# A change to a kernel

A Trainium2 kernel in raw Bass. Each change is traced through the code before it is run; then its result is given, and at the end why.

## The inputs

The reference program's inputs, by name, type and shape:

~~~text
L0_attn_x: float32 [1, 1024, 256]
L0_attn_wq: float32 [256, 256]
L0_attn_wk: float32 [256, 256]
L0_attn_wv: float32 [256, 256]
L0_attn_wo: float32 [256, 256]
L0_ffn_gate_weight: float32 [64, 256]
L0_ffn_w_gate: float32 [64, 256, 96]
L0_ffn_w_up: float32 [64, 256, 96]
L0_ffn_w_down: float32 [64, 96, 256]
~~~

## The kernel

This version passes the check below. Parts that the changes do not touch are left out, as marked.

~~~python
from contextlib import ExitStack
import concourse.bass as bass
from concourse import mybir
F32 = mybir.dt.float32
F32R = mybir.dt.float32r
BF16 = mybir.dt.bfloat16
I32 = mybir.dt.int32
U32 = mybir.dt.uint32
ALU = mybir.AluOpType
ACT = mybir.ActivationFunctionType
AX = mybir.AxisListType
P = 128
N = 1024
D = 256
NT = N // P
DC = D // P
H = 16
DK = D // H
HG = 4
G = H // HG
VW = 32
VC = 20
E = 64
K = 8
I = 96
W_ROW = DC * 2 * I
EXTRA = 32
EXTRA_BITS = 5
CAP = P + EXTRA
EG = 4
NG = E // EG
XR = 272
ID, SLOT_AT = D, D + K
XROWS = N * K + 2 * P
SPILL_UNITS = 2 * P
TURN = 21
SPILL_TURNS = 3
BIG = float(1 << 20)
SLOT_BASE = float(1 << 14)
GBUFS = 4
MASKED = -1.0e30
TAKEN = -3.0e38
EPS = 1e-5
LN_BATCHES = (0, 2, 5, NT)
BOUNDED = "the table is made of experts clamped to E - 1"
B_BANKS, PV_BANK, A_BANKS = (0, 1, 2), 3, (5, 6, 7)
RING, GU_BANKS, EXTRA_BANK = (0, 1, 2), (5, 3), 7
HALF = N // 2
CT = NT // 2
SLOTS = 3
STEPS = [(0, kt) for kt in reversed(range(CT))] + [(1, kt) for kt in reversed(range(NT))]
NS = len(STEPS)
MAXIMA_AT = ((-1, NS, 68), (0, CT, 176), (0, NS, 296), (1, NS, 464), (2, NS, 576))
SUMS_FROM = 16
OUT_START, LAST_OUT = 14, 36
NEG_LAG = 2
STAGE_DMAS = 5
BEFORE_EXPERTS = 2
def a_units(i):
    if i < CT:
        low, width = [], (i + 1) * P
    else:
        low, width = [((j,), 0, HALF, False) for j in range(HG)], (i + 1 - CT) * P
    heads = min(HG, HALF // width)
    return low + [(tuple(range(j, j + heads)), HALF if i >= CT else 0, width, True) for j in range(0, HG, heads)]
def queries(step):
    half, kt = STEPS[step]
    return max(kt * P, half * HALF), (half + 1) * HALF
def attention_order():
    stream = []
    for g in range(G):
        tiles = list(reversed(range(CT))) + list(reversed(range(CT, NT)))
        for n, i in enumerate(tiles):
            units = a_units(i)
            for u, (heads, _, width, _) in enumerate(units):
                stream.append((len(heads) * width // P, [("max", g, i, u)]))
                if u == min(NEG_LAG, len(units) - 1) and n == CT:
                    stream.append((0, [("neg", g, 0)]))
                if u == min(NEG_LAG, len(units) - 1) and n == 0 and g > 0:
                    stream.append((0, [("neg", g - 1, 1)]))
        if g == G - 1:
# ... lines 82 to 85 left out
    for g in range(-1, G + 1):
        for step in range(NS):
            for j in range(HG):
                here = at[(g, step, j)] = []
                if (step, j) == (7, HG - 1) and 0 <= g < G:
                    here += [("post", g, 0)]
                if (step, j) == (3, HG - 1) and g >= 1:
                    here += [("post", g - 1, 1)]
                if (g, step, j) == (1, 5, 3):
# ... lines 95 to 103 left out
                for (at_0, units_0), (at_1, units_1) in zip([((-1, 0), 0)] + marks, marks):
                    if at_0 < now <= at_1 or (at_0[1] == NS and (at_0[0] + 1, 0) < now <= at_1):
                        first = at_0[1] if at_0[0] == at_1[0] else 0
                        span = sum(weight[first:at_1[1]]) * HG
                        done = sum(weight[first:step]) * HG + weight[step] * (j + 1)
                        share = units_0 + (units_1 - units_0) * done // span
                        break
                while stream and (taken < share or stream[0][0] == 0):
                    work, units = stream.pop(0)
                    taken += work
                    here += units
    return at
def ring_order():
    order = [("x", 0, 0), ("x", 0, 1)]
    for n in range(NG):
        for p in range(2):
            order += [("x", n + 1, p)] if n + 1 < NG else []
            order += [("y", n, p)]
    return order
def build(nc, x, cos, sin, w_in, w_out, w_gu, w_down, out):
    ctx = ExitStack()
    with ctx:
        def sb(name, shape, dt=F32):
            return ctx.enter_context(nc.sbuf_tensor(name, shape, dt))
        def sem(name):
            return ctx.enter_context(nc.semaphore(name))
        def dram(name, shape, dt=F32):
            return nc.dram_tensor(name, shape, dt).ap()
        WIN = 3 * D + E
        LUMP = 2 * P
# ... lines 134 to 142 left out
        ident_b = sb("ident_b", [P, P], BF16)
        ones_b = sb("ones_b", [P, P], BF16)
        zero_b = sb("zero_b", [P, P], BF16)
        before_b = sb("before_b", [P, P], BF16)
        base_b = sb("base_b", [P, P], BF16)
        mask_kq = sb("mask_kq", [P, P], BF16)
        fill_b = sb("fill_b", [P, 512], BF16)
        zero = sb("zero", [P, 512])
        part = sb("part", [P, 1])
# ... lines 152 to 155 left out
        minus_half = sb("minus_half", [P, NT])
        v_aug = sb("v_aug", [P, NT, H, VC])
        mx = sb("mx", [P, 2, 2, HG, CT])
        mx_low = sb("mx_low", [P, 2, HG, CT])
        neg_hi = sb("neg_hi", [HG * CT, 2, 2, P], F32R)
        neg_lo = sb("neg_lo", [HG * CT, 2, 2, P], F32R)
        att_raw = sb("att_raw", [P, N])
        rec = sb("rec", [P, 4, HG])
        att = sb("att", [P, NT, D])
# ... lines 165 to 196 left out
        table_gi = sb("table_gi", [1, SPILL_UNITS, 3], I32)
        chosen_before = att_flat[:, 0:NT * E // 2].bitcast(BF16).rearrange("p (t e) -> p t e", e=E)
        attT_first = rows_sb[:, 0:N]
        attT = rows_sb[:, N:2 * N]
        front = ExitStack()
        def front_sb(name, shape, dt=F32):
            return front.enter_context(nc.sbuf_tensor(name, shape, dt))
# ... lines 204 to 210 left out
        front.close()
        probs = sb("probs", [P, 2, HG, HALF])
        g_second = sb("gate_up_second", [P, EG * W_ROW])
        d_second = sb("down_second", [P, EG * D])
# ... lines 215 to 226 left out
        slot1 = [second.enter_context(nc.sbuf_tensor(name, [P, 2, HG, HALF], F32R)) for name in ("qz1", "kz1")]
# ... lines 228 to 236 left out
        def hidden_part(n):
            return work[0:I, h_at + n * h_size:h_at + (n + 1) * h_size].rearrange("p (e n) -> p e n", e=2)
# ... lines 239 to 244 left out
        part_hi = third.enter_context(nc.sbuf_tensor("part_hi", [P, 2, 4, LUMP], F32R))
        part_lo = third.enter_context(nc.sbuf_tensor("part_lo", [P, 2, 4, LUMP], F32R))
# ... lines 247 to 250 left out
        ps = ctx.enter_context(nc.psum_tensor("ps", [P, 8, 512], F32))
# ... lines 252 to 257 left out
        s_vchain = sem("vector_chain")
# ... lines 259 to 278 left out
        s_ap = sem("a_unit_made")
# ... lines 280 to 286 left out
        s_acc = sem("att_out")
# ... lines 288 to 346 left out
        CONSTS = 11
        SPILL_LOADS = 16 * 3 * EG
        CLEARS = (4, 4, 2)
# ... lines 350 to 358 left out
        def a_bank(unit):
            return ps[:, A_BANKS[a_no[unit] % len(A_BANKS)], :]
        def b_no(g, step, j):
            return (g * NS + step) * HG + j
        def head_rows(tile, g, j, tile_no, rows_):
            c, t = divmod(tile_no, CT)
            return tile[g % SLOTS][0:rows_, c, j, t * P:(t + 1) * P]
        def ring_bank(kind, n, p):
            return ps[:, RING[ring_no[(kind, n, p)] % len(RING)], :]
        def wait_ring(eng, kind, n, p):
            turn = ring_no[(kind, n, p)] - len(RING)
            if turn >= 0:
                was, m, q = ring[turn]
                eng.wait_ge(s_Xe[q], m + 1) if was == "x" else eng.wait_ge(s_ye, 2 * m + q + 1)
        def gate_up_banks(p):
            return ps[0:I, GU_BANKS[p]:GU_BANKS[p] + 2, :]
        def token_half(tile, c, row=64):
            return tile[row:P, c, :, :].rearrange("p h n -> p (h n)")
        def loop_groups(eng, more, body):
            with eng.Fori(1, SPILL_TURNS + 1) as turn:
                with eng.If(turn <= more):
                    with eng.Fori(0, TURN) as u:
                        body(turn * TURN + u + (1 - TURN))
        def load_more(eng):
            return eng.value_load(steps_i[0:1, 0:1], min_val=0, max_val=SPILL_TURNS)
# ... lines 384 to 394 left out
            def store_parts(m):
                for w, (tile, ready) in enumerate(((part_hi, s_hi), (part_lo, s_lo))):
                    sp.wait_ge(ready, 2 * m + 2)
                    sp.dma_start(qk_parts[:, w, :].rearrange("(b p) n -> p b n", p=P)[:, :, m * LUMP:(m + 1) * LUMP],
                                 tile[:, m % 2, :, :].bitcast(F32)).then_inc(s_parts[m % 2], 16)
# ... lines 400 to 412 left out
            def place_negmax(g, c):
                sp.wait_ge(s_neg, neg_order.index((g, c)) + 1)
                for r, src in ((96, neg_hi), (97, neg_lo)):
                    sp.dma_start(qz[g % SLOTS][r:r + 1, c, :, :].bitcast(F32).rearrange("o h (i q) -> o (h i) q", q=P),
                                 src[:, g % 2, c, :].bitcast(F32)).then_inc(s_negd[g % SLOTS][c], 16)
# ... lines 418 to 428 left out
            def load_gate_up(n):
                sp.dma_start(wgu[n % 2], w_gu[n].rearrange("p e w -> p (e w)")).then_inc(s_wg[n % 2], 16)
            def load_down(n):
                sp.dma_start(wdn[n % 2][0:I, :], w_down[n].rearrange("i e d -> i (e d)")).then_inc(s_wd[n % 2], 16)
            def registers(table, top):
                _, v = nc.values_load_multi_w_load_instructions(
                    table, engines=[mybir.EngineType.SP], min_val=0, max_val=top,
                    skip_runtime_bounds_check_because=BOUNDED)
                return v
            def load_rows(n):
                b = n % 2
                at = registers(first_i[0:1, n * EG:(n + 1) * EG], N * K)
                for e in range(EG):
                    sp.dma_start(xe[b][:, e, :], xd[bass.ds(at[e], P), :]).then_inc(s_xm[b], 16)
                for e in range(EG):
                    sp.dma_start(xe[b][e * EXTRA:(e + 1) * EXTRA, EG, :],
                                 xd[bass.ds(at[e] + P, EXTRA), :]).then_inc(s_xx[b], 16)
# ... lines 446 to 501 left out
            def spill_group(s):
                sp.wait_ge(s_ssc, s * 16)
                sp.dma_start(drop_now[:, :], drop_spill[:, bass.ds(s, 1), :].rearrange("p s a -> p (s a)")).then_inc(s_spill, 16)
                load_spill(s)
# ... lines 506 to 526 left out
        def _(pool):
            chained = [0]
            def link(ins):
                chained[0] += 1
                ins.then_inc(s_pchain, 1)
                pool.wait_ge(s_pchain, chained[0])
# ... lines 533 to 537 left out
            def spare_keys(b, w):
                pool.memset(token_half(kz[b], w, 0).bitcast(F32), 1.0).then_inc(s_clear[b], 1)
            spare_keys(0, 0)
            for n, (lo, hi) in enumerate(zip(LN_BATCHES, LN_BATCHES[1:])):
                pool.wait_ge(s_var, hi)
                pool.tensor_tensor(rstd[:, lo:hi], var_eps[:, lo:hi], minus_half[:, lo:hi], ALU.pow).then_inc(s_rstd, 1)
                if n == 0:
                    spare_keys(0, 1)
                    pool.memset(ones[:, :], 1.0).then_inc(s_ones, 1)
            def constants(n):
                if n == 0:
                    link(pool.memset(ident_b[:, :], 0.0))
                    pool.affine_select(out=ident_b[:, :], in_=ident_b[:, :], compare_op=ALU.not_equal, fill=1.0, base=0,
                                       pattern=[[-1, P]], channel_multiplier=1).then_inc(s_const, 1)
                    pool.memset(ones_b[:, :], 1.0).then_inc(s_const, 1)
                    pool.memset(zero_b[:, :], 0.0).then_inc(s_const, 1)
                if n == 0:
                    pool.memset(chosen_before[:, 0, :], 0.0).then_inc(s_before, 1)
                if n == 1:
                    link(pool.memset(base_b[:, :], 0.0))
                    pool.affine_select(out=base_b[:, :], in_=base_b[:, :], compare_op=ALU.not_equal, fill=SLOT_BASE, base=0,
                                       pattern=[[-1, P]], channel_multiplier=1).then_inc(s_const, 1)
                    link(pool.memset(before_b[:, :], 1.0))
                    pool.affine_select(out=before_b[:, :], in_=before_b[:, :], compare_op=ALU.is_gt, fill=0.0, base=0,
                                       pattern=[[1, P]], channel_multiplier=-1).then_inc(s_const, 1)
                if n == 2:
# ... lines 564 to 566 left out
                if n == 3:
                    pool.memset(fill_b[:, :], 0.0).then_inc(s_const, 1)
                if n == 4:
                    pool.iota(part[:, :], [[0, 1]], base=0, channel_multiplier=1,
                              allow_small_or_imprecise_dtypes=True).then_inc(s_const, 1)
                    pool.iota(part_i[:, 0:1], [[0, 1]], base=0, channel_multiplier=1).then_inc(s_const, 1)
                    pool.iota(unit_at[:, :], [[EXTRA, SPILL_UNITS]], base=0, channel_multiplier=0,
                              allow_small_or_imprecise_dtypes=True).then_inc(s_const, 1)
                if n == 6:
                    link(pool.memset(rows[:, :, D:XR], 0.0))
                    pool.iota(rows[:, :, ID], [[P * K, NT]], base=0, channel_multiplier=K,
                              allow_small_or_imprecise_dtypes=True).then_inc(s_pad, 1)
                if n == 5 and VC > DK + 1:
                    link(pool.memset(v_aug[:, :, :, DK + 1:VC], 0.0))
                if n == 5:
                    pool.memset(v_aug[:, :, :, DK:DK + 1], 1.0).then_inc(s_const, 1)
            def add_choices(t):
                pool.wait_ge(s_chosen, t)
                pool.wait_ge(s_before, t)
                pool.tensor_tensor(chosen_before[:, t, :], chosen_before[:, t - 1, :], chosen[:, t - 1, :],
                                   ALU.add).then_inc(s_before, 1)
            for t in range(NT):
# ... lines 589 to 607 left out
            def scatter(source, at, signal):
                pool.indirect_dma_start(yd[:, :], bass.IndirectOffsetOnAxis(ap=at, axis=0), source, None,
                                        bounds_check=N * K - 1, oob_is_err=False).then_inc(signal, 16)
            for n in range(NG):
                b = n % 2
# ... lines 613 to 619 left out
            def spill_group(s):
                pool.wait_ge(s_sye, s + 1)
                pool.sem_inc(s_sbeg, 1)
                scatter(yx_sb[0], dst[:, 0, EG:EG + 1], s_ssc)
# ... lines 624 to 628 left out
        def _(act):
            act.dma_start(cos_sb[:, :, :], cos).then_inc(s_rope_tab, 16)
            act.dma_start(sin_sb[:, :, :], sin).then_inc(s_rope_tab, 16)
            act.wait_ge(s_zero, 1)
            def zeros(lo, hi, n):
                return zero[lo:hi, :].rearrange("p (a n) -> p a n", a=1).to_broadcast([hi - lo, n, 512])
            act.dma_start(xd[N * K:XROWS, :].rearrange("(a p) d -> p a d", p=P),
                          zero[:, 0:XR].rearrange("p (a n) -> p a n", a=1).to_broadcast([P, 2, XR])).then_inc(s_filled, 16)
            def spare_queries(b, w):
                act.activation(token_half(qz[b], w).rearrange("p (a n) -> p a n", n=512), zeros(64, P, HG),
                               ACT.Copy).then_inc(s_clear[b], 1)
            spare_queries(0, 0)
            spare_queries(0, 1)
            def xT_out(t):
                act.wait_ge(s_xT, t + 1)
                act.activation(xnT[:, :, t * P:(t + 1) * P],
                               ps[:, t % 2, 0:DC * P].rearrange("p (c n) -> p c n", n=P), ACT.Copy).then_inc(s_xTe, 1)
            def v_out(t):
                act.wait_ge(s_projv, t + 1)
                bank = ps[:, 4 + t % 2, :]
                act.activation(logits[:, t, :], bank[:, D:D + E], ACT.Copy)
                act.activation(v_aug[:, t, :, 0:DK], bank[:, 0:D].rearrange("p (h c) -> p h c", c=DK),
                               ACT.Copy).then_inc(s_vlog, 1)
            def hi_out(t):
                m = t // 2
                act.wait_ge(s_qkT, t + 1)
                if m >= 2:
                    act.wait_ge(s_parts[m % 2], 32 * (m // 2))
                act.activation(part_hi[:, m % 2, :, t % 2 * P:(t % 2 + 1) * P],
                               ps[:, 6 + t % 2, :].rearrange("p (b n) -> p b n", n=P), ACT.Copy).then_inc(s_hi, 1)
            xT_out(0)
            for t in range(NT):
# ... lines 661 to 666 left out
            spare_queries(1, 0)
            spare_queries(1, 1)
            for b in range(2):
                act.wait_ge(s_parts[b], 64)
            for w in range(2):
                act.activation(token_half(qz[2], w).rearrange("p (a n) -> p a n", n=512), zeros(64, P, HG), ACT.Copy)
                act.activation(token_half(kz[2], w).rearrange("p (a n) -> p a n", n=512), zeros(64, P, HG),
                               ACT.Copy, bias=1.0).then_inc(s_clear[2], 1)
            def exps(g, step, j):
                if (g, step) > (0, 1):
                    act.wait_ge(s_pv, g * NS + step - 1)
                lo, hi = queries(step)
                n = b_no(g, step, j)
                act.wait_ge(s_bp, n + 1)
                act.activation(probs[:, step % 2, j, lo % HALF:HALF],
                               ps[:, B_BANKS[n % len(B_BANKS)], lo % HALF:HALF],
                               ACT.Exp, scale=DK ** -0.5).then_inc(s_be, 1)
            def att_out(g, q):
                act.wait_ge(s_pv, g * NS + (CT, NS)[q])
                if g >= 1:
                    act.wait_ge(s_ap, a_no[("post", g - 1, q)] + 1)
                act.activation(att_raw[:, q * HALF:(q + 1) * HALF], ps[:, PV_BANK + q, :], ACT.Copy).then_inc(s_acc, 1)
            def tanh(n, p, width):
                act.wait_ge(s_gu, n * 2 + p + 1)
                act.activation(th[p][:, :, 0:width], gate_up_banks(p)[:, :, 0:width], ACT.Tanh,
                               scale=0.5).then_inc(s_th, 1)
            def xT_pair(n):
                act.wait_ge(s_X, n * 2 + 1)
                if n >= 2:
                    act.wait_ge(s_gu, 2 * n - 3)
                act.activation(xT[n % 2][:, 0:2, :, 0:P],
                               ring_bank("x", n, 0).rearrange("p (e c n) -> p e c n", e=2, c=DC),
                               ACT.Copy).then_inc(s_Xe[0], 1)
            def result(n, p):
                b = n % 2
                act.wait_ge(s_dn, n * 2 + p + 1)
                if p == 0 and n >= 2:
                    act.wait_ge(s_ysc[b], 16 * (EG + 1) * (n // 2))
                bank = ring_bank("y", n, p)
                for e in range(2):
                    i = 2 * p + e
                    last = act.activation(y_sb[b][:, i * D:(i + 1) * D], bank[:, e * D:(e + 1) * D], ACT.Copy)
                last.then_inc(s_ye, 1)
            def spare_result(n):
                act.wait_ge(s_dnx, n + 1)
                act.activation(yx_sb[n % 2], ps[:, EXTRA_BANK, D:2 * D], ACT.Copy).then_inc(s_yxe, 1)
            def spill_group(s):
                act.wait_ge(s_sgu, s + 1)
                act.activation(spill_th, ps[0:I, GU_BANKS[0], 0:2 * EG * EXTRA].rearrange("p (e w n) -> p e w n", e=EG, w=2)
                               [:, :, 0, :], ACT.Tanh, scale=0.5).then_inc(s_sth, 1)
                act.wait_ge(s_sdn, s + 1)
                act.wait_ge(s_sdst, s + 1)
                if isinstance(s, int):
                    act.wait_ge(s_ysc[0], 16 * (EG + 1) * NG // 2)
                else:
                    act.wait_ge(s_ssc, s * 16)
                act.activation(yx_sb[0], ps[:, EXTRA_BANK, D:2 * D], ACT.Copy).then_inc(s_sye, 1)
            def experts():
                xT_pair(0)
                for n in range(NG):
                    if n == 1:
                        act.wait_ge(s_d, 1)
                        act.activation(logits[:, :, :], logits[:, :, :], ACT.Exp).then_inc(s_e, 1)
                    tanh(n, 0, CAP)
                    tanh(n, 1, CAP)
                    if n + 1 < NG:
                        xT_pair(n + 1)
                    result(n, 0)
                    result(n, 1)
                    spare_result(n)
                spill_group(0)
                act.wait_ge(s_table, 2)
                more = load_more(act)
                loop_groups(act, more, spill_group)
            for g in range(G):
                if g == BEFORE_EXPERTS:
                    att_out(g - 1, 1)
                    experts()
                for step in range(NS):
                    for j in range(HG):
                        exps(g, step, j)
                    if step == 1 and g > 0 and g != BEFORE_EXPERTS:
                        att_out(g - 1, 1)
                    if step == CT + 1:
                        att_out(g, 0)
            att_out(G - 1, 1)
            act.wait_ge(s_aT, 1)
            act.activation(attT[:, HALF:N], ps[:, 0, :], ACT.Copy).then_inc(s_aTe, 1)
        @block.tensor
        def _(pe):
            def x_transpose(t):
                pe.wait_ge(s_xn, t + 1)
                if t >= 2:
                    pe.wait_ge(s_xTe, t - 1)
                for c in range(DC):
                    last = pe.transpose(ps[:, t % 2, c * P:(c + 1) * P], rows[:, t, c * P:(c + 1) * P], ident[:, :])
                last.then_inc(s_xT, 1)
            def project(t):
                pe.wait_ge(s_xTe, t + 1)
                if t >= 2:
                    pe.wait_ge(s_rope, 3 * (t - 1))
                for c in range(DC):
                    last = pe.matmul(ps[:, 2 + t % 2, 0:2 * D], xnT[:, c, t * P:(t + 1) * P],
                                     w_in_sb[:, c, 0:2 * D], start=(c == 0), stop=(c == DC - 1))
                last.then_inc(s_proj, 1)
            def project_v(t):
                if t >= 2:
                    pe.wait_ge(s_vlog, t - 1)
                for c in range(DC):
                    last = pe.matmul(ps[:, 4 + t % 2, 0:WIN - 2 * D], xnT[:, c, t * P:(t + 1) * P],
                                     w_in_sb[:, c, 2 * D:WIN], start=(c == 0), stop=(c == DC - 1))
                last.then_inc(s_projv, 1)
            def qk_transpose(t):
                pe.wait_ge(s_rot, t + 1)
                if t >= 2:
                    pe.wait_ge(s_lo, t - 1)
                for b in range(4):
                    last = pe.transpose(ps[:, 6 + t % 2, b * P:(b + 1) * P], qk_rot[:, t % 2, b * P:(b + 1) * P],
                                        ident[:, :])
                last.then_inc(s_qkT, 1)
            pe.wait_ge(s_ident, 1)
            x_transpose(0)
            pe.wait_ge(s_wqk, 16)
            for t in range(NT):
                if t + 1 < NT:
                    x_transpose(t + 1)
                project(t)
                if t == 0:
                    pe.wait_ge(s_wload, 32)
                if t >= 1:
                    qk_transpose(t - 1)
                project_v(t)
            qk_transpose(NT - 1)
            pe.wait_ge(s_const, CONSTS)
            def counts():
                pe.wait_ge(s_chosen, NT)
                pe.wait_ge(s_before, NT)
                everywhere = chosen[:, :, :].rearrange("p t e -> p (t e)")
                pe.matmul(ps[:, 3, 0:E], ones_b[:, :], chosen_before[:, NT - 1, :], start=True, stop=False)
                pe.matmul(ps[:, 3, 0:E], ones_b[:, :], chosen[:, NT - 1, :], start=False, stop=True)
                pe.matmul(ps[:, 4, :], before_b[:, :], everywhere, start=True, stop=False)
                pe.matmul(ps[:, 4, :], base_b[:, :], everywhere, start=False, stop=False)
                pe.matmul(ps[:, 4, :], ones_b[:, :], chosen_before[:, :, :].rearrange("p t e -> p (t e)"),
                          start=False, stop=True).then_inc(s_cnt, 1)
            counts()
            pe.wait_ge(s_lo, NT)
            def a_free(unit):
                n = a_no[unit]
                if n >= len(A_BANKS):
                    pe.wait_ge(s_ad, n - len(A_BANKS) + 1)
                return a_bank(unit)
            def max_scores(g, i, u):
                heads, lo, width, diagonal = a_units(i)[u]
                if u == 0:
                    for c in range(1 if i < CT else 2):
                        pe.wait_ge(s_staged[g % SLOTS][c], 16 * STAGE_DMAS * (g // SLOTS + 1))
                    pe.wait_ge(s_clear[g % SLOTS], CLEARS[g % SLOTS])
                bank = a_free(("max", g, i, u))
                for n, j in enumerate(heads):
                    last = pe.matmul(bank[:, n * width:(n + 1) * width], head_rows(qz, g, j, i, 96),
                                     kz[g % SLOTS][0:96, lo // HALF, j, 0:width], start=True, stop=True,
                                     skip_group_check=True)
                    if diagonal:
                        last = pe.matmul(bank[:, (n + 1) * width - P:(n + 1) * width], mask_kq[:, :], ident_b[:, :],
                                         start=False, stop=True, skip_group_check=True)
                last.then_inc(s_ap, 1)
            def neg_transpose(g, c):
                bank = a_free(("neg", g, c))
                if c == 1:
                    pe.wait_ge(s_mx, g + 1)
                else:
                    pe.wait_ge(s_ad, a_no[("max", g, 0, 0)] + 1)
                pe.transpose(bank[0:HG * CT, 0:P], mx[:, g % 2, c, :, :].rearrange("p h i -> p (h i)"),
                             ident[:, :]).then_inc(s_ap, 1)
            def scores(g, step, j):
                half, kt = STEPS[step]
                lo, hi = queries(step)
                n = b_no(g, step, j)
                if n >= len(B_BANKS):
                    pe.wait_ge(s_be, n - len(B_BANKS) + 1)
                a = lo % HALF
                bank = ps[:, B_BANKS[n % len(B_BANKS)], :]
                last = pe.matmul(bank[:, a:HALF], head_rows(kz, g, j, kt, P), qz[g % SLOTS][:, half, j, a:HALF],
                                 start=True, stop=True, skip_group_check=True)
                if lo == kt * P:
                    last = pe.matmul(bank[:, a:a + P], ident_b[:, :], mask_kq[:, :], start=False, stop=True,
                                     skip_group_check=True)
                last.then_inc(s_bp, 1)
            def pv(g, step):
                half, kt = STEPS[step]
                lo, hi = queries(step)
                pe.wait_ge(s_be, b_no(g, step, HG - 1) + 1)
                if step in (0, CT):
                    if g >= 1:
                        pe.wait_ge(s_acc, 2 * (g - 1) + half + 1)
                    pe.matmul(ps[:, PV_BANK + half, :], zero_b[:, :], fill_b[:, :], start=True, stop=True)
                for j in range(HG):
                    last = pe.matmul(ps[VW * j:VW * j + VC, PV_BANK + half, lo % HALF:HALF],
                                     v_aug[:, kt, g * HG + j, :], probs[:, step % 2, j, lo % HALF:HALF],
                                     start=False, stop=True, skip_group_check=True)
                last.then_inc(s_pv, 1)
            def post(g, q):
                bank = a_free(("post", g, q))
                pe.wait_ge(s_acc, 2 * g + q + 1)
                for t in range(4):
                    last = pe.transpose(bank[:, t * P:(t + 1) * P], att_raw[:, (4 * q + t) * P:(4 * q + t + 1) * P],
                                        ident[:, :])
                last.then_inc(s_ap, 1)
            def spread_columns(q):
                bank = a_free(("table", q))
                pe.wait_ge(s_ones, 1)
                pe.wait_ge(s_spread, 1)
                lo, hi = ((0, 2 * SPILL_UNITS), (2 * SPILL_UNITS, 3 * SPILL_UNITS))[q]
                pe.matmul(bank[:, 0:hi - lo], ones[:, :], spread[:, lo:hi], start=True, stop=True).then_inc(s_ap, 1)
            def att_transpose(c, t):
                bank = a_free(("att", c, t))
                pe.wait_ge(s_att, (4, 2 * G - 1)[c])
                pe.transpose(bank[:, 0:P], att[:, t, c * P:(c + 1) * P], ident[:, :]).then_inc(s_ap, 1)
            def out_part(c, t):
                bank = a_free(("out", c, t))
                pe.wait_ge(s_ad, a_no[("att", c, t)] + 1)
                pe.matmul(bank[:, 0:D], (attT_first, attT)[c][:, t * P:(t + 1) * P], w_out_sb[:, c, :],
                          start=True, stop=True).then_inc(s_ap, 1)
            def transpose_pair(n, p):
                if p == 0:
                    pe.wait_ge(s_xm[n % 2], 16 * EG * (n // 2 + 1))
                wait_ring(pe, "x", n, p)
                bank = ring_bank("x", n, p)
                for e in range(2):
                    for c in range(DC):
                        last = pe.transpose(bank[:, (2 * e + c) * P:(2 * e + c + 1) * P],
                                            xe[n % 2][:, 2 * p + e, c * P:(c + 1) * P], ident[:, :])
                last.then_inc(s_X, 1)
            def transpose_spare(n):
                pe.wait_ge(s_xx[n % 2], 16 * EG * (n // 2 + 1))
                if n >= 2:
                    pe.wait_ge(s_yxe, n - 1)
                for c in range(DC):
                    last = pe.transpose(ps[:, EXTRA_BANK, c * P:(c + 1) * P],
                                        xe[n % 2][:, EG, c * P:(c + 1) * P], ident[:, :])
                last.then_inc(s_Xx, 1)
# ... lines 908 to 923 left out
            def down(n, p):
                pe.wait_ge(s_h, n * 2 + p + 1)
                wait_ring(pe, "y", n, p)
                bank = ring_bank("y", n, p)
                for e in range(2):
                    last = pe.matmul(bank[:, e * D:(e + 1) * D], hh[p][:, e, 0:P],
                                     wdn[n % 2][0:I, (2 * p + e) * D:(2 * p + e + 1) * D], start=True, stop=True)
                last.then_inc(s_dn, 1)
            def spare_down(n):
                pe.wait_ge(s_Xxe, min(n + 2, NG))
                for e in range(EG):
                    last = pe.matmul(ps[EXTRA * e:EXTRA * (e + 1), EXTRA_BANK, D:2 * D], hh[e // 2][:, e % 2, P:CAP],
                                     wdn[n % 2][0:I, e * D:(e + 1) * D], start=True, stop=True, skip_group_check=True)
                last.then_inc(s_dnx, 1)
            def spill_group(s):
# ... lines 939 to 949 left out
                for e in range(EG):
                    for w in range(2):
                        at_bank = (2 * e + w) * EXTRA
                        for c in range(DC):
                            at = e * W_ROW + (2 * c + w) * I
                            last = pe.matmul(ps[0:I, GU_BANKS[0], at_bank:at_bank + EXTRA], wgu[0][:, at:at + I],
                                             xT[0][:, e, c, P:CAP], start=(c == 0), stop=(c == DC - 1),
                                             skip_group_check=True)
                last.then_inc(s_sgu, 1)
                pe.wait_ge(s_sh, s + 1)
                for e in range(EG):
                    last = pe.matmul(ps[EXTRA * e:EXTRA * (e + 1), EXTRA_BANK, D:2 * D], spill_h[:, e, :],
                                     wdn[0][0:I, e * D:(e + 1) * D], start=True, stop=True, skip_group_check=True)
                last.then_inc(s_sdn, 1)
            def experts():
# ... lines 965 to 967 left out
                transpose_spare(0)
                pe.wait_ge(s_acc, 2 * BEFORE_EXPERTS)
                for n in range(NG):
                    gate_up(n, 0)
# ... lines 972 to 989 left out
            for g in range(-1, G + 1):
                if g == BEFORE_EXPERTS:
                    pv(g - 1, NS - 1)
                    experts()
                for step in range(NS):
                    half, kt = STEPS[step]
                    if step in (0, CT) and 0 <= g < G:
                        pe.wait_ge(s_negd[g % SLOTS][half], 32 * (g // SLOTS + 1))
                    if step == 0 and g == 0:
                        pe.wait_ge(s_smap, 1)
                    for j in range(HG):
                        if 0 <= g < G:
                            scores(g, step, j)
                        for kind, *what in a_at[(g, step, j)]:
                            make[kind](*what)
                        if j == 1 and 0 <= g < G and step >= 1:
                            pv(g, step - 1)
                        if j == 1 and g >= 1 and g != BEFORE_EXPERTS and step == 0:
                            pv(g - 1, NS - 1)
            pe.wait_ge(s_att, 2 * G)
# ... lines 1010 to 1013 left out
            for m in range(CT // 2):
                for t in (2 * m, 2 * m + 1):
                    last = pe.matmul(ps[:, 1 + m, t % 2 * D:(t % 2 + 1) * D], attT[:, (CT + t) * P:(CT + t + 1) * P],
                                     w_out_sb[:, 1, :], start=True, stop=True)
                last.then_inc(s_op, 1)
        @block.vector
        def _(dve):
            chained = [0]
            def link(ins):
                chained[0] += 1
                ins.then_inc(s_vchain, 1)
                dve.wait_ge(s_vchain, chained[0])
            def measure(t):
                dve.wait_ge(s_x[t], 16)
                link(dve.bn_stats(stats[:, t, :], x_sb[:, t, :]))
                link(dve.bn_aggr(moments[:, t, :], stats[:, t, :]))
                dve.tensor_scalar(var_eps[:, t:t + 1], moments[:, t, 1:2], EPS, None, ALU.add).then_inc(s_var, 1)
            def normalise(t):
                dve.wait_ge(s_rstd, sum(t >= border for border in LN_BATCHES))
                dve.tensor_scalar(rows[:, t, 0:D], x_sb[:, t, :], moments[:, t, 0:1], rstd[:, t:t + 1],
                                  ALU.subtract, ALU.mult).then_inc(s_xn, 1)
# ... lines 1035 to 1040 left out
                def table(tab):
                    return tab[:, t, :].rearrange("p (a c) -> p a c", a=1).to_broadcast([P, heads, DK])
# ... lines 1043 to 1047 left out
            def lo_out(t):
                m = t // 2
                dve.wait_ge(s_hi, t + 1)
                if m >= 2:
                    dve.wait_ge(s_parts[m % 2], 32 * (m // 2))
                here = slice(t % 2 * P, (t % 2 + 1) * P)
                dve.tensor_tensor(part_lo[:, m % 2, :, here], ps[:, 6 + t % 2, :].rearrange("p (b n) -> p b n", n=P),
                                  part_hi[:, m % 2, :, here].bitcast(F32), ALU.subtract).then_inc(s_lo, 1)
            def top(t):
                dve.wait_ge(s_vlog, t + 1)
                dve.max(top_v[:, t, :], logits[:, t, :]).then_inc(s_top, 1)
            def replace(t):
                dve.wait_ge(s_top, t + 1)
                dve.match_replace(slot_map[:, t, :], top_v[:, t, :], logits[:, t, :], TAKEN).then_inc(s_rep, 1)
            def choose(t):
                dve.wait_ge(s_rep, t + 1)
                dve.tensor_tensor(chosen[:, t, :], slot_map[:, t, :], logits[:, t, :], ALU.not_equal).then_inc(s_chosen, 1)
# ... lines 1065 to 1071 left out
            for t in range(NT):
                rotate(t)
                if t + LN_BATCHES[1] + 1 < NT:
                    normalise(t + LN_BATCHES[1] + 1)
                if t >= 2:
                    choose(t - 2)
                if t >= 1:
                    top(t - 1)
                    lo_out(t - 1)
                    replace(t - 1)
            top(NT - 1)
            choose(NT - 2)
            replace(NT - 1)
            choose(NT - 1)
            lo_out(NT - 1)
            def by_expert(vector):
                return vector[:, :].rearrange("p (a e) -> p a e", a=1).to_broadcast([P, NT, E])
            dve.wait_ge(s_const, CONSTS)
            def count_and_map():
                dve.wait_ge(s_cnt, 1)
                dve.wait_ge(s_ones, 1)
                counted = ps[:, 4, :].rearrange("p (t e) -> p t e", e=E)
                link(dve.tensor_copy(cnt[:, :], ps[:, 3, 0:E]))
                link(dve.tensor_tensor_scan(c_end[:, :], ones[:, 0:E], cnt[:, :], 0.0, ALU.mult, ALU.add))
                link(dve.scalar_tensor_tensor(first_row[:, :], c_end[:, :], 1.0, cnt[:, :], ALU.add, ALU.subtract))
                link(dve.tensor_tensor(slot_map[:, :, :], counted, by_expert(first_row), ALU.add))
                dve.sem_inc(s_smap, 1)
                dve.wait_ge(s_pad, 1)
                for t in range(NT):
                    dve.max(slot_f[:, t, :], slot_map[:, t, :]).then_inc(s_slotf, 1)
                    dve.max(rows[:, t, SLOT_AT:SLOT_AT + K], slot_map[:, t, :]).then_inc(s_row, 1)
                    dve.wait_ge(s_slotf, t + 1)
                    dve.tensor_scalar(slot_i[:, t, :], slot_f[:, t, :], -1.0 - SLOT_BASE, None, ALU.add).then_inc(s_sloti, 1)
            count_and_map()
            def differences():
                dve.tensor_tensor(logits[:, :, :], logits[:, :, :], top_v[:, :, 0:1].to_broadcast([P, NT, E]),
                                  ALU.subtract).then_inc(s_d, 1)
            def weights():
                dve.wait_ge(s_e, 1)
                link(dve.tensor_tensor(logits[:, :, :], logits[:, :, :], chosen[:, :, :], ALU.mult))
                link(dve.tensor_reduce(top_s[:, :], logits[:, :, :], AX.X, ALU.add))
                link(dve.reciprocal(top_r[:, :], top_s[:, :]))
            def weights_of_rank(k, part):
                if part == 0:
                    link(dve.tensor_tensor(same, slot_map[:, :, :], slot_f[:, :, k:k + 1].to_broadcast([P, NT, E]),
                                           ALU.is_equal))
                    link(dve.tensor_tensor(same, same, logits[:, :, :], ALU.mult))
                else:
                    link(dve.tensor_reduce(w_now[:, :], same, AX.X, ALU.add))
                    link(dve.scalar_tensor_tensor(w_rank[:, :, k], w_now[:, :], 0.5, top_r[:, :], ALU.mult, ALU.mult))
# ... lines 1122 to 1154 left out
            def spill_units():
                link(dve.tensor_tensor(picked, vectors[:, :, :], ident[:, 0:E].rearrange("p (a e) -> p a e", a=1)
                                       .to_broadcast([P, 4, E]), ALU.mult))
                link(dve.tensor_reduce(columns[:, :], picked, AX.X, ALU.add))
                link(dve.tensor_scalar(rest, unit_at[:, :], columns[:, 1:2], None, ALU.is_ge))
                link(dve.scalar_tensor_tensor(inside, unit_at[:, :], columns[:, 0:1], rest, ALU.is_ge, ALU.subtract))
                for a, column in enumerate((part[:, 0:1], columns[:, 2:3], columns[:, 3:4])):
                    last = dve.tensor_scalar(spread[:, a * SPILL_UNITS:(a + 1) * SPILL_UNITS], inside, column, None, ALU.mult)
                last.then_inc(s_spread, 1)
# ... lines 1164 to 1186 left out
            def use_max(g, i, u):
                unit = ("max", g, i, u)
                heads, _, width, diagonal = a_units(i)[u]
                bank = a_bank(unit)[:, 0:len(heads) * width].rearrange("p (h n) -> p h n", n=width)
                here = slice(heads[0], heads[-1] + 1)
                dve.wait_ge(s_ap, a_no[unit] + 1)
                best = mx[:, g % 2, i // CT, here, i % CT] if diagonal else mx_low[:, g % 2, here, i % CT]
                dve.tensor_reduce(best, bank, AX.X, ALU.max).then_inc(s_ad, 1)
                if i == CT and u == len(a_units(i)) - 1:
                    dve.wait_ge(s_ad, a_no[unit] + 1)
                    dve.tensor_tensor(mx[:, g % 2, 1, :, :], mx[:, g % 2, 1, :, :], mx_low[:, g % 2, :, :],
                                      ALU.max).then_inc(s_mx, 1)
            def use_neg(g, c):
                unit = ("neg", g, c)
                dve.wait_ge(s_ap, a_no[unit] + 1)
                if g >= 2:
                    dve.wait_ge(s_negd[g - 2][c], 32)
                bank = a_bank(unit)[0:HG * CT, 0:P]
                link(dve.tensor_scalar(neg_hi[:, g % 2, c, :], bank, -1.0, None, ALU.mult))
                dve.scalar_tensor_tensor(neg_lo[:, g % 2, c, :], bank, -1.0, neg_hi[:, g % 2, c, :].bitcast(F32),
                                         ALU.mult, ALU.subtract).then_inc(s_neg, 1)
                dve.wait_ge(s_neg, neg_order.index((g, c)) + 1)
                dve.sem_inc(s_ad, 1)
            def use_post(g, q):
                unit = ("post", g, q)
                dve.wait_ge(s_ap, a_no[unit] + 1)
                bank = a_bank(unit).rearrange("p (t h c) -> p t h c", h=HG, c=VW)
                link(dve.reciprocal(rec[:, :, :].rearrange("p t (h a) -> p t h a", a=1), bank[:, :, :, DK:DK + 1]))
                dve.tensor_tensor(
                    att[:, 4 * q:4 * q + 4, g * HG * DK:(g + 1) * HG * DK].rearrange("p t (h c) -> p t h c", c=DK),
                    bank[:, :, :, 0:DK],
                    rec[:, :, :].rearrange("p t (h a) -> p t h a", a=1).to_broadcast([P, 4, HG, DK]),
                    ALU.mult).then_inc(s_att, 1)
                dve.wait_ge(s_att, 2 * g + q + 1)
                dve.sem_inc(s_ad, 1)
            summed, projected = [0], {}
            def use_att(c, t):
                unit = ("att", c, t)
                if (c, t) == (0, 0):
                    dve.wait_ge(s_scat, 16 * NT * K)
                dve.wait_ge(s_ap, a_no[unit] + 1)
                dve.tensor_copy((attT_first, attT)[c][:, t * P:(t + 1) * P], a_bank(unit)[:, 0:P]).then_inc(s_ad, 1)
            def use_out(c, t):
                unit = ("out", c, t)
                dve.wait_ge(s_ap, a_no[unit] + 1)
                if summed[0]:
                    dve.wait_ge(s_rsum, summed[0])
                projected[t] = a_no[unit] + 1
                dve.tensor_tensor(x_sb[:, t, :], a_bank(unit)[:, 0:D], x_sb[:, t, :], ALU.add).then_inc(s_ad, 1)
            def hidden(n, p):
                dve.wait_ge(s_th, n * 2 + p + 1)
                if n >= 1:
                    dve.wait_ge(s_dn, 2 * n + p - 1)
                    dve.wait_ge(s_dnx, n)
                bank = gate_up_banks(p)
                dve.scalar_tensor_tensor(sg[p][:, :, :], th[p][:, :, :], 1.0, bank[:, :, 0:CAP],
                                         ALU.add, ALU.mult).then_inc(s_sg, 1)
                dve.wait_ge(s_sg, n * 2 + p + 1)
                dve.tensor_tensor(hh[p][:, :, :], sg[p][:, :, :], bank[:, :, CAP:2 * CAP], ALU.mult).then_inc(s_h, 1)
            def xT_pair(n):
                dve.wait_ge(s_X, n * 2 + 2)
                if n >= 2:
                    dve.wait_ge(s_gu, 2 * n - 2)
                dve.tensor_copy(xT[n % 2][:, 2:4, :, 0:P], ring_bank("x", n, 1)
                                .rearrange("p (e c n) -> p e c n", e=2, c=DC)).then_inc(s_Xe[1], 1)
            def xT_spare(n):
                dve.wait_ge(s_Xx, n + 1)
                if n >= 2:
                    dve.wait_ge(s_gu, 2 * n - 2)
                dve.tensor_copy(xT[n % 2][:, :, :, P:CAP].rearrange("p e c n -> p c e n"),
                                ps[:, EXTRA_BANK, 0:D].rearrange("p (c e n) -> p c e n", c=DC, e=EG)).then_inc(s_Xxe, 1)
            def address(n):
                if n == 0:
                    dve.wait_ge(s_drop, 2 * (EG + 1))
                dve.wait_ge(s_xm[n % 2], 16 * EG * (n // 2 + 1))
                dve.wait_ge(s_xx[n % 2], 16 * EG * (n // 2 + 1))
                if n >= 4:
                    dve.wait_ge(s_ysc[n % 2], 16 * (EG + 1) * (n // 2 - 1))
                own = at_slot[:, n, :].rearrange("p (e a) -> p e a", a=1).to_broadcast([P, EG + 1, K])
                link(dve.tensor_tensor(later[:, :, :], xe[n % 2][:, :, SLOT_AT:SLOT_AT + K], own, ALU.is_gt))
                link(dve.tensor_reduce(rank[:, :], later[:, :, :], AX.X, ALU.add))
                link(dve.tensor_tensor(rank[:, :], rank[:, :], xe[n % 2][:, :, ID], ALU.add))
                dve.tensor_tensor(dst[:, n % 4, :], rank[:, :], drop[:, n, :], ALU.add).then_inc(s_dst, 1)
# ... lines 1270 to 1351 left out
def kernel(**inputs):
# ... lines 1353 to 1359 left out
    sin = np.repeat(np.sin(ang), 2, axis=1).astype(f32) * np.tile(np.array([-1, 1], f32), DK // 2)
    def by_tile(a):
        return np.ascontiguousarray(a.reshape(NT, P, DK).transpose(1, 0, 2))
# ... lines 1363 to 1373 left out
    args = [nc.dram_tensor(k, v.shape, mybir.dt.from_np(v.dtype), kind="ExternalInput").ap() for k, v in arrays.items()]
    out = nc.dram_tensor("out", (N, D), F32, kind="ExternalOutput").ap()
# ... lines 1376 to 1379 left out
~~~

## The check

Each version is built for the chip and then run in the instruction-level simulator with its race detector on. The run must end, and the outputs must be finite and agree with the reference within bounds. A version can fail by a data race, a semaphore race, a deadlock, NaN or inf, wrong values, a read of memory that it has not written, or a refusal by the build. The simulator fills memory that was never written with NaN and refuses most reads of bytes that still belong to an earlier tile. The race detector takes semaphore waits and drains, with what follows from them, as order. Queue order serves between TensorE's matmuls and transposes, except in the row-tile case below; on another engine it does not order a compute instruction's write after an earlier compute instruction's read, whatever the distance. It also counts as data races, when nothing orders them, two engines on one PSUM bank and 32-partition quadrant, reads included; two matmuls from different row tiles of one tiling mode into one bank and quadrant; and two Pool instructions in which different Q7 cores both read or both write the same 16 partitions, the cores being counted from each operand's start partition. A wait on an engine's compute instruction covers its earlier compute instructions. Most reads of SBUF or PSUM bytes last written under another tensor's name are refused, padding included.

## Change 1, to the kernel above

~~~diff
--- before.py
+++ after.py
@@ -43,7 +43,7 @@
 EPS = 1e-5
 LN_BATCHES = (0, 2, 5, NT)
 BOUNDED = "the table is made of experts clamped to E - 1"
-B_BANKS, PV_BANK, A_BANKS = (0, 1, 2), 3, (5, 6, 7)
+B_BANKS, PV_BANK, A_BANKS = (0, 1, 2), 3, (4, 5, 6, 7)
 RING, GU_BANKS, EXTRA_BANK = (0, 1, 2), (5, 3), 7
 HALF = N // 2
 CT = NT // 2
@@ -685,7 +685,7 @@
                 act.wait_ge(s_pv, g * NS + (CT, NS)[q])
                 if g >= 1:
                     act.wait_ge(s_ap, a_no[("post", g - 1, q)] + 1)
-                act.activation(att_raw[:, q * HALF:(q + 1) * HALF], ps[:, PV_BANK + q, :], ACT.Copy).then_inc(s_acc, 1)
+                act.activation(att_raw[:, q * HALF:(q + 1) * HALF], ps[:, PV_BANK, :], ACT.Copy).then_inc(s_acc, 1)
             def tanh(n, p, width):
                 act.wait_ge(s_gu, n * 2 + p + 1)
                 act.activation(th[p][:, :, 0:width], gate_up_banks(p)[:, :, 0:width], ACT.Tanh,
@@ -745,9 +745,9 @@
                 for step in range(NS):
                     for j in range(HG):
                         exps(g, step, j)
-                    if step == 1 and g > 0 and g != BEFORE_EXPERTS:
+                    if step == 0 and g > 0 and g != BEFORE_EXPERTS:
                         att_out(g - 1, 1)
-                    if step == CT + 1:
+                    if step == CT:
                         att_out(g, 0)
             att_out(G - 1, 1)
             act.wait_ge(s_aT, 1)
@@ -804,9 +804,9 @@
                 everywhere = chosen[:, :, :].rearrange("p t e -> p (t e)")
                 pe.matmul(ps[:, 3, 0:E], ones_b[:, :], chosen_before[:, NT - 1, :], start=True, stop=False)
                 pe.matmul(ps[:, 3, 0:E], ones_b[:, :], chosen[:, NT - 1, :], start=False, stop=True)
-                pe.matmul(ps[:, 4, :], before_b[:, :], everywhere, start=True, stop=False)
-                pe.matmul(ps[:, 4, :], base_b[:, :], everywhere, start=False, stop=False)
-                pe.matmul(ps[:, 4, :], ones_b[:, :], chosen_before[:, :, :].rearrange("p t e -> p (t e)"),
+                pe.matmul(ps[:, B_BANKS[1], :], before_b[:, :], everywhere, start=True, stop=False)
+                pe.matmul(ps[:, B_BANKS[1], :], base_b[:, :], everywhere, start=False, stop=False)
+                pe.matmul(ps[:, B_BANKS[1], :], ones_b[:, :], chosen_before[:, :, :].rearrange("p t e -> p (t e)"),
                           start=False, stop=True).then_inc(s_cnt, 1)
             counts()
             pe.wait_ge(s_lo, NT)
@@ -857,11 +857,11 @@
                 lo, hi = queries(step)
                 pe.wait_ge(s_be, b_no(g, step, HG - 1) + 1)
                 if step in (0, CT):
-                    if g >= 1:
-                        pe.wait_ge(s_acc, 2 * (g - 1) + half + 1)
-                    pe.matmul(ps[:, PV_BANK + half, :], zero_b[:, :], fill_b[:, :], start=True, stop=True)
+                    if g >= 1 or half == 1:
+                        pe.wait_ge(s_acc, 2 * g + half)
+                    pe.matmul(ps[:, PV_BANK, :], zero_b[:, :], fill_b[:, :], start=True, stop=True)
                 for j in range(HG):
-                    last = pe.matmul(ps[VW * j:VW * j + VC, PV_BANK + half, lo % HALF:HALF],
+                    last = pe.matmul(ps[VW * j:VW * j + VC, PV_BANK, lo % HALF:HALF],
                                      v_aug[:, kt, g * HG + j, :], probs[:, step % 2, j, lo % HALF:HALF],
                                      start=False, stop=True, skip_group_check=True)
                 last.then_inc(s_pv, 1)
@@ -1090,7 +1090,7 @@
             def count_and_map():
                 dve.wait_ge(s_cnt, 1)
                 dve.wait_ge(s_ones, 1)
-                counted = ps[:, 4, :].rearrange("p (t e) -> p t e", e=E)
+                counted = ps[:, B_BANKS[1], :].rearrange("p (t e) -> p t e", e=E)
                 link(dve.tensor_copy(cnt[:, :], ps[:, 3, 0:E]))
                 link(dve.tensor_tensor_scan(c_end[:, :], ones[:, 0:E], cnt[:, :], 0.0, ALU.mult, ALU.add))
                 link(dve.scalar_tensor_tensor(first_row[:, :], c_end[:, :], 1.0, cnt[:, :], ALU.add, ALU.subtract))
~~~

### Trace

1. Hunks in order.
 - Constants: `A_BANKS` becomes (4, 5, 6, 7), so bank 4 joins the A rotation. `B_BANKS`, `PV_BANK` = 3, `GU_BANKS` = (5, 3) and `EXTRA_BANK` = 7 are kept.
 - `att_out`: reads bank 3 for both halves instead of `PV_BANK + q`.
 - ACT main loop: `att_out(g - 1, 1)` moves from after step 1 to after step 0. `att_out(g, 0)` moves from after step CT + 1 = 5 to after CT = 4.
 - `counts`: three matmuls move from bank 4 to `B_BANKS[1]` = bank 1.
 - `pv`: both halves accumulate in bank 3. The `s_acc` wait becomes `2 * g + half`, under `g >= 1 or half == 1`.
 - `count_and_map`: `counted` reads bank 1.

2. New start of the A rotation. Unit 0 now takes bank 4, then 5, 6, 7; unit 4 returns to bank 4 and waits `s_ad >= 1`. Who used bank 4 before? `project_v` for even t, read by ACT in `v_out`, whose second copy increments `s_vlog`. PE's `counts` waits `s_chosen >= NT`; `choose(7)` waits `s_rep`, `replace` waits `s_top`, and `top(7)` waits `s_vlog >= 8`. A wait on an engine's compute instruction covers its earlier compute instructions, so both `v_out` copies are covered. Bank 4 is idle at unit 0. Banks 6 and 7 are closed by `pe.wait_ge(s_lo, NT)`.

3. Bank 1 in `counts`. Earlier use: `x_transpose` of odd t, read by `xT_out`. `project(7)` has waited `s_xTe >= 8`, so ACT has finished with bank 1 before the counts matmuls. The first has `start=True`, the others `start=False`, with nothing else of PE's in that bank between them. The Trainium skill's PSUM page says a first matmul with the flag clears the bits of its bank and quadrants, so the sum is clean. `NT * E` = 512 fp32 fills exactly one bank.

4. Does a score overwrite bank 1 before DVE reads it? `scores(0, 0, 1)` has n = 1 and needs no `s_be` wait. However, PE runs `if step == 0 and g == 0: pe.wait_ge(s_smap, 1)` before the j loop, and for g = -1 no scores are issued. DVE raises `s_smap` by `sem_inc` after `link(...)` of the addition that reads `counted`; that link waits for completion. Scores therefore follow the read. The same wait covers `cnt` in bank 3 before `pv(0, 0)`. During g = -1 PE fills only banks 4 to 7 while DVE reads 1 and 3, so no collision arises. DVE reaches the A units after `count_and_map`, whose `s_cnt` PE has already issued, so that start cannot lock.

5. One PV bank, by values. `s_acc` is raised once per `att_out`: (g, 0) brings 2g + 1, (g, 1) brings 2g + 2.
 - g = 0, step 0: no wait; the bank is free by step 4.
 - g = 0, step 4: waits 1 = `att_out(0, 0)`.
 - g = 1, step 0: waits 2 = `att_out(0, 1)`. Step 4: waits 3 = `att_out(1, 0)`.
 - g = 3, step 4: waits 7 = `att_out(3, 0)`.
 Each is exactly the read of the previous contents. In the other direction `att_out(g, 0)` waits `s_pv >= 12g + 4`, all of half 0, and PE cannot write bank 3 again until `s_acc`. Neither collision nor lost sum follows. The zero matmul rewrites all 512 columns and 128 partitions, so old sums and pad rows are cleared.

6. Could the new waits form a cycle at step 4? `pv(g, 4)` is issued at PE step 5, j = 1, after `scores(g, 5, 0)` and `(g, 5, 1)`, which need at most exps (g, 4, 2). It then needs exps (g, 4, 3) and `att_out(g, 0)`. ACT runs exps (g, 4, 0..3), waiting `s_pv >= 12g + 3`, and then `att_out(g, 0)`, waiting 12g + 4: that is `pv(g, 3)`, issued at PE step 4, j = 1. Its other wait, `post(g - 1, 0)`, is placed at (g - 1, 7, 3), also earlier on PE. No cycle. With the old placement, after step 5, ACT would first need exps (g, 5, 2) and (g, 5, 3), whose scores come after `pv(g, 4)` on PE; the moved line avoids that.

7. The same at the group border. `pv(1, 0)` at (1, 1, 1) waits `s_acc >= 2`. ACT reaches `att_out(0, 1)` after exps (1, 0, 3); it needs `s_pv >= 12`, from `pv(0, 11)` at PE (1, 0, 1), which needs only exps (0, 11, 3). exps (1, 0, j) needs `s_pv >= 11`, from `pv(0, 10)` at (0, 11, 1). `post(0, 1)` at (1, 3, 3) waits `s_acc >= 2`, already reached. For g = 2 ACT runs `att_out(1, 1)` before `experts()`, and PE runs `pv(1, 11)` before its own; `pv(2, 0)` then waits 4, already there. For the tail, PE's g = 4 trip issues `pv(3, 11)` at step 0, and ACT's final `att_out(3, 1)` waits `s_pv >= 48`, then `post(2, 1)` from (3, 3, 3). It all runs through.

8. Bank 4 against the expert phase. `gate_up_banks(1)` is banks 3 and 4. Bank 3: `pe.wait_ge(s_acc, 2 * BEFORE_EXPERTS)` = 4 covers `att_out(1, 1)`. Bank 4 may hold a recent A unit that DVE is still reducing. Is that read ordered before `gate_up(0, 1)`? The head of `experts` and `gate_up` are partly left out. `gate_up(0, 1)` multiplies the second pair of `xT`, which DVE's `xT_pair` writes under `s_Xe[1]`; consuming that data requires the wait, and DVE's expert work for the pair follows its earlier A units if its main loop, left out, follows PE's order. `transpose_spare(0)` already writes bank 7, an A bank in both versions, so a drain of A units is needed there regardless. No printed line shows a gap.

9. Leaving the experts. The last use of bank 4 is tanh and `hidden` of the last group. `down(15, 1)` waits `s_h`, raised by the last DVE read, which itself followed `s_th`. The spill groups use `GU_BANKS[0]` = 5 and bank 7, not 4. An A unit in bank 4 is therefore safe after PE's `down`. Which unit meets bank 7 first shifts with the modulus; its last reader is ACT's spill copy under `s_sye`. The closing lines of PE's `experts` are left out, so the exact wait is not visible, and this is a residual risk rather than a finding.

10. One more A unit in flight: did any dependence lean on the distance of three? `neg_transpose` c = 0 waits `s_ad` for unit ("max", g, 0, 0) by number; c = 1 waits `s_mx`. `out_part` waits `s_ad` for its own `att` unit. `post` and `att_transpose` wait `s_acc` and `s_att`. DVE waits `s_ap` by unit number and ACT does so for `att_raw`. `a_free` and `a_bank` both use `len(A_BANKS)`, so bank and wait agree: unit 5 takes bank 5 and waits `s_ad >= 2`, the release of unit 1. The numbers are per unit, not per bank, so nothing leaned on three.

11. Legality: PE still writes only PSUM, ACT and DVE read fp32 PSUM, and each DVE instruction has one PSUM tensor input. `pv` outputs start at partitions 0, 32, 64, 96 of one bank: column tiles with disjoint partitions, which the PSUM page allows. No allocation grows.

12. Weighing. The riskiest new access is the zero matmul on the shared bank 3, closed by `pe.wait_ge(s_acc, 2 * g + half)` with the earlier `att_out` placement keeping it free of a cycle. Bank 1 closes on `s_smap`. The remaining doubt is the bank 4 and bank 7 handover around the partly unseen expert code. The forecast is that the version passes.

Verdict before the run: it passes the check (chance of passing: 88 in 100).

### Result

The version passed the check. It also gave the right result on a Trainium2 chip.

## Why change 1 passed

A near version failed with a data race:

~~~text
PsumBankConflict: PSUM bank conflict (core 0): DVE READ(ps) and the earlier PE WRITE(ps) both use PSUM bank 4, partitions 0-31, and nothing orders them: the earlier instruction is PE instruction #87 and engine DVE is only synchronized with PE instructions through #85.
Prior Instruction I-3300 :  PE Matmult out=[dt.float32@ps_set+2432:[[4096, 128], [1, 128]]] in=[dt.bfloat16@ident_b_set:[[128, 128], [1, 128]], dt.bfloat16@mask_kq_set:[[128, 128], [1, 128]]] start_tensor_calc=False stop_tensor_calc=True tile_size=(128, 128) tile_position=(0, 0)  update:S[a_unit_made]++1
[cut]
~~~

From that version to this one:

~~~diff
--- before.py
+++ after.py
@@ -805,7 +805,7 @@
                 pe.matmul(ps[:, 3, 0:E], ones_b[:, :], chosen_before[:, NT - 1, :], start=True, stop=False)
                 pe.matmul(ps[:, 3, 0:E], ones_b[:, :], chosen[:, NT - 1, :], start=False, stop=True)
-                pe.matmul(ps[:, 4, :], before_b[:, :], everywhere, start=True, stop=False)
-                pe.matmul(ps[:, 4, :], base_b[:, :], everywhere, start=False, stop=False)
-                pe.matmul(ps[:, 4, :], ones_b[:, :], chosen_before[:, :, :].rearrange("p t e -> p (t e)"),
+                pe.matmul(ps[:, B_BANKS[1], :], before_b[:, :], everywhere, start=True, stop=False)
+                pe.matmul(ps[:, B_BANKS[1], :], base_b[:, :], everywhere, start=False, stop=False)
+                pe.matmul(ps[:, B_BANKS[1], :], ones_b[:, :], chosen_before[:, :, :].rearrange("p t e -> p (t e)"),
                           start=False, stop=True).then_inc(s_cnt, 1)
             counts()
@@ -1091,5 +1091,5 @@
                 dve.wait_ge(s_cnt, 1)
                 dve.wait_ge(s_ones, 1)
-                counted = ps[:, 4, :].rearrange("p (t e) -> p t e", e=E)
+                counted = ps[:, B_BANKS[1], :].rearrange("p (t e) -> p t e", e=E)
                 link(dve.tensor_copy(cnt[:, :], ps[:, 3, 0:E]))
                 link(dve.tensor_tensor_scan(c_end[:, :], ones[:, 0:E], cnt[:, :], 0.0, ALU.mult, ALU.add))
~~~

The easiest place to break was the handover from `counts` to attention. Bank 4 is now the first of `A_BANKS`, and on the g = -1 trip PE runs `max_scores` with no wait on `s_smap`. So `counted` must not lie in bank 4. The deciding lines put the three matmuls and `counted` in `B_BANKS[1]`, bank 1. PE next writes that bank in `scores`, behind `pe.wait_ge(s_smap, 1)`, which DVE raises after the linked read.

The near version kept both in bank 4. Its message shows PE instruction #87, an `ident_b`/`mask_kq` matmul raising `a_unit_made`, at offset 2432 = 4 × 512 + 384. That fits the diagonal mask of the first A unit (width 512). DVE was synchronized only through #85, likely the last `counts` matmul. The read is likely `counted`. In the original kernel `A_BANKS` began at 5, and bank 4's next PE writer, `pv` of half 1, came after `s_smap`.

The rule, in the message and the Trainium skill's PSUM page, forbids two engines in one bank and quadrant unordered. The near version on a chip: not run.

The shared bank 3 holds too: each zero matmul but the very first waits for the previous `att_out`, which now runs one step earlier (only `att_out(1, 1)` keeps its place ahead of `experts()`), before the exps whose scores follow that `pv`.

The trace in hindsight. The forecast was right. Step 4 decided the place where the near version broke: bank 1 is read before `s_smap` lets scores in, while the g = -1 units use banks 4 to 7. Steps 5 to 7 close the shared bank 3; recounted, the `s_acc` waits are 1, 2, 3 and 7 as stated, and `s_pv` reaches 48 at the tail.



Steps 8 and 9 rested partly on left-out lines of `experts`, `gate_up` and `spill_group`, and step 10 leaned on unseen DVE order. The run settles these doubts for the simulator; the chip's right result is one observation and gives no proof of order.

To carry over. When a PSUM bank joins a rotation, list every earlier user of that bank and find, for the first new writer, the wait that covers the last reader on another engine. If that wait guards only a different rotation, the earlier user must sit in a bank which that wait does guard, or the first new writer must get a wait that covers that last reader.
